# A change to a kernel

A Trainium2 kernel in raw Bass. Each change is traced through the code before it is run; then its result is given, and at the end why.

## The inputs

From the reference program:

~~~python
kernel_name = 'mk_gnn_resnorm_d1_gnn_r8_119b18'
_drawn_inputs = setup_inputs
def setup_inputs(seed: int=0):
    np.random.seed(seed)
    _w = jnp.asarray
    def _rec_inputs():
        import jax
        import jax.numpy as jnp
        _gk = jax.random.key(seed)
        x = -0.0003713 + 1 * jax.random.normal(jax.random.fold_in(_gk, 1), (12500, 128), jnp.float32)
        _s = jax.random.randint(jax.random.fold_in(_gk, 2), (100000,), 0, 12500, jnp.int32)
        _d = jax.random.randint(jax.random.fold_in(_gk, 3), (100000,), 0, 12500, jnp.int32)
        _loop = jnp.arange(12500, dtype=jnp.int32)
        src = jnp.concatenate([_s, _d, _loop])
        dst = jnp.concatenate([_d, _s, _loop])
        _o = jnp.argsort(dst, stable=True)
        src = src[_o]
        dst = dst[_o]
        edge_type_8 = jax.random.randint(jax.random.fold_in(_gk, 12), (212500,), 0, 8, jnp.int32)
        return (x, src, dst, edge_type_8)
    x, src, dst, edge_type_8 = _rec_inputs()
    def _L0_gnn_setup():
        import jax, jax.numpy as jnp
        import numpy as np
        N_NODES = 12500
        N_EDGES = 75000
        HID = 128
        N_ETYPES = 8
        key = jax.random.key(seed)
        ks = jax.random.split(key, 10)
        s = 1.0 / np.sqrt(HID)
        return {'h': jax.random.normal(ks[0], (N_NODES, HID), dtype=jnp.float32), 'edge_index': jax.random.randint(ks[1], (2, N_EDGES), 0, N_NODES, dtype=jnp.int64), 'edge_type': jax.random.randint(ks[2], (N_EDGES,), 0, N_ETYPES, dtype=jnp.int64), 'message_W': jax.random.uniform(ks[3], (N_ETYPES, HID, HID), jnp.float32, -s, s), 'message_b': jax.random.uniform(ks[4], (N_ETYPES, HID), jnp.float32, -s, s), 'gru_w_ih': jax.random.uniform(ks[5], (3 * HID, HID), jnp.float32, -s, s), 'gru_w_hh': jax.random.uniform(ks[6], (3 * HID, HID), jnp.float32, -s, s), 'gru_b_ih': jax.random.uniform(ks[7], (3 * HID,), jnp.float32, -s, s), 'gru_b_hh': jax.random.uniform(ks[8], (3 * HID,), jnp.float32, -s, s)}
    _L0_gnn_all = _L0_gnn_setup()
    _L0_gnn_in = {k: v for k, v in _L0_gnn_all.items() if k in ('message_W', 'message_b', 'gru_w_ih', 'gru_w_hh', 'gru_b_ih', 'gru_b_hh')}
    del _L0_gnn_all
    return {'x': x, 'src': src, 'dst': dst, 'edge_type_8': edge_type_8, 'L0_gnn_message_W': _L0_gnn_in['message_W'], 'L0_gnn_message_b': _L0_gnn_in['message_b'], 'L0_gnn_gru_w_ih': _L0_gnn_in['gru_w_ih'], 'L0_gnn_gru_w_hh': _L0_gnn_in['gru_w_hh'], 'L0_gnn_gru_b_ih': _L0_gnn_in['gru_b_ih'], 'L0_gnn_gru_b_hh': _L0_gnn_in['gru_b_hh']}
def setup_inputs(seed=0):
    import zlib
    import numpy as np
    out = dict(_drawn_inputs(seed))
    spreads = {}
    factors = {'L0_gnn_gru_b_ih': 4.308, 'L0_gnn_gru_b_hh': 5.666}
    for name, (base, spread) in spreads.items():
        noise = np.random.default_rng([zlib.crc32(name.encode()), seed]).standard_normal(out[name].shape)
        drawn = base * np.exp(spread * noise) if base else spread * noise
        out[name] = jnp.asarray(drawn.astype(out[name].dtype))
    for name, factor in factors.items():
        out[name] = (out[name] * factor).astype(out[name].dtype)
    return out
~~~

## The kernel

This version passes the check below. Parts that the changes do not touch are left out, as marked.

~~~python
from contextlib import ExitStack
import concourse.bass as bass
from concourse import mybir
P = 128
F32 = mybir.dt.float32
BF16 = mybir.dt.bfloat16
I32 = mybir.dt.int32
ALU = mybir.AluOpType
ACT = mybir.ActivationFunctionType
AX = mybir.AxisListType.X
EPS = 1e-5
NEWTON = 3
def gnn_kernel(nc, x, src, dst, etype, w_msg, b_msg, w_ih, w_hh, b_ih, b_hh, out):
    ds = bass.ds
    NODES, HID = x.shape
# ... lines 16 to 18 left out
    NODE_TILES = -(-NODES // P)
    ROUND = -(-TILES // NODE_TILES)
    GROUPS = (6, 6, 5)
    START = (0, 6, 12)
    SPAN = 16
    WINDOW = 64
    LAG = 2
    LAST = TILES - (NODE_TILES - 1) * ROUND
    LAST_GROUPS = 2
    assert sum(GROUPS) == ROUND and LAST == GROUPS[0] + GROUPS[1] and HID == P
    BLOCKS = -(-TILES // P)
# ... lines 30 to 34 left out
    NODE_LAST = NODES - (NODE_TILES - 1) * P
    GATE = 3 * HID
# ... lines 37 to 39 left out
    PARTS = 3
    acc = nc.dram_tensor("message_rows", (ACC_ROWS, HID), F32, kind="Internal").ap()
    ctx = ExitStack()
    with ctx:
        def sb(name, shape, dt=F32):
            return ctx.enter_context(nc.sbuf_tensor(name, shape, dt))
        def pb(name):
            return ctx.enter_context(nc.psum_tensor(name, [P, 512], F32))
        def sem(name):
            return ctx.enter_context(nc.semaphore(name))
        dst_rows = sb("dst_rows", [P, BLOCKS, P], I32)
        src_rows = sb("src_rows", [P, BLOCKS, P], I32)
        type_rows = sb("type_rows", [P, BLOCKS, P], I32)
        src_f = sb("src_f", [P, BLOCKS, P])
# ... lines 54 to 59 left out
        first_dst = sb("first_dst", [1, ROW], I32)
        offset = sb("offset", [1, ROW], I32)
        round_dst = sb("round_dst", [NODE_TILES, ROUND], I32)
        round_off = sb("round_off", [NODE_TILES, ROUND])
        round_rise = sb("round_rise", [NODE_TILES, ROUND])
        bound = sb("bound", [1, NODE_TILES], I32)
# ... lines 66 to 70 left out
        fits = sb("fits", [1, 1], I32)
        ident = sb("ident", [P, P])
        ones = sb("ones", [P, P])
        row0 = sb("row0", [P, P])
        earlier = sb("earlier", [P, P])
        iota_i = sb("iota_i", [P, SPAN], I32)
        iota_f = sb("iota_f", [P, SPAN])
        spare_i = sb("spare_i", [P, 1], I32)
        spare_f = sb("spare_f", [P, 1])
        w_type = sb("w_type", [P, TYPES, HID])
        b_type = sb("b_type", [P, HID])
        b_wide = sb("b_wide", [P, TYPES * HID])
        w_ih_rows = sb("w_ih_rows", [P, 3, HID])
        w_hh_rows = sb("w_hh_rows", [P, 3, HID])
        w_ih_T = sb("w_ih_T", [P, GATE])
        w_hh_T = sb("w_hh_T", [P, GATE])
        bi_row = sb("bi_row", [1, GATE])
        bh_row = sb("bh_row", [1, GATE])
# ... lines 89 to 91 left out
        bias_parts = sb("bias_parts", [P, 512], BF16)
        rows012 = sb("rows012", [P, P], BF16)
        zeros_f = sb("zeros_f", [P, 512])
        idx = sb("idx", [P, ROUND], I32)
        rows = sb("rows", [P, ROUND, HID])
        rest = [sb(f"rest{c}", [P, n, HID]) for c, n in enumerate(GROUPS)]
        parts = [sb(f"parts{c}", [P, n, PARTS, HID], BF16) for c, n in enumerate(GROUPS)]
        node_mask = [sb(f"node_mask{c}", [P, n, SPAN], BF16) for c, n in enumerate(GROUPS)]
        type_mask = [sb(f"type_mask{c}", [P, n, P], BF16) for c, n in enumerate(GROUPS)]
        onehot = [sb(f"onehot{c}", [P, n, SPAN, TYPES], BF16) for c, n in enumerate(GROUPS)]
# ... lines 102 to 127 stand in the diff
        g_idx = sb("g_idx", [P, 1], I32)
        g_col = sb("g_col", [P, 1])
        g_wide = g_square[0]
        g_types = sb("g_types", [P, TYPES])
        g_rows = sb("g_rows", [P, HID])
# ... lines 133 to 138 left out
        g_row = sb("g_row", [P, 1], I32)
        g_msg = g_square[4]
        g_sum = g_square[5]
        g_acc = sb("g_acc", [P, HID])
# ... lines 143 to 150 stand in the diff
        src_in = sem("src_in")
        type_in = sem("type_in")
        weights_in = sem("weights_in")
        consts = sem("consts")
# ... lines 155 to 158 left out
        src0_turned = sem("src0_turned")
# ... lines 160 to 169 left out
        turned_copied = sem("turned_copied")
        bad_ready = sem("bad_ready")
        bad_summed = sem("bad_summed")
        fits_ready = sem("fits_ready")
        gathered = [sem(f"gathered{k}") for k in range(ROUND)]
        hi_ready = [sem(f"hi_ready{c}") for c in range(3)]
        rest_ready = [sem(f"rest_ready{c}") for c in range(3)]
# ... lines 177 to 182 left out
        tiles_done = [sem(f"tiles_done{c}") for c in range(3)]
        sums_read = [sem(f"sums_read{c}") for c in range(3)]
        sums_copied = [sem(f"sums_copied{c}") for c in range(3)]
        applied = sem("applied")
        window_added = [sem(f"window_added{c}") for c in range(2)]
        added = sem("added")
        x_in = sem("x_in")
        x_kept = sem("x_kept")
        xt_ready = sem("xt_ready")
# ... lines 192 to 198 stand in the diff
        d_ready = sem("d_ready")
        zd_ready = sem("zd_ready")
        h_ready = sem("h_ready")
        y_ready = sem("y_ready")
        stats_ready = sem("stats_ready")
        mv_ready = sem("mv_ready")
        root_step = [sem(f"root_step{n}") for n in range(3 + 3 * NEWTON)]
        out_ready = sem("out_ready")
        out_stored = sem("out_stored")
# ... lines 208 to 221 left out
        g_added = sem("g_added")
        g_acc_in = sem("g_acc_in")
        g_acc_turned = sem("g_acc_turned")
# ... lines 225 to 230 stand in the diff
        def load_flag(engine):
            engine.wait_ge(fits_ready, 1)
            return nc.values_load(fits[0:1, 0:1], engines=[engine.engine], min_val=0, max_val=1,
# ... lines 234 to 239 stand in the diff
            for r in range(LAG + 2):
                body(r, False)
            with engine.Fori(LAG + 2, NODE_TILES - 2) as r:
# ... lines 243 to 249 left out
        def wait_used(engine, semaphore, count):
            if not (isinstance(count, int) and count == 0):
                engine.wait_ge(semaphore, count)
        @block.sync
        def _(sp):
            def load_rows(tile, values, done):
                whole = (BLOCKS - 1) * P * P
                sp.dma_start(tile[:, 1:BLOCKS - 1, :],
                             values[P * P:whole].rearrange("(b p e) -> p b e", p=P, e=P)).then_inc(done, 16)
                sp.dma_start(tile[0:FULL, BLOCKS - 1, :],
                             values[whole:whole + FULL * P].rearrange("(p e) -> p e", e=P)).then_inc(done, 16)
                sp.dma_start(tile[FULL:FULL + 1, BLOCKS - 1, 0:REST],
                             values[EDGES - REST:EDGES].rearrange("(p e) -> p e", p=1)).then_inc(done, 16)
            sp.dma_start(src_rows[:, 0, :], src[0:P * P].rearrange("(p e) -> p e", e=P)).then_inc(src0_in, 16)
            sp.dma_start(dst_rows[:, 0, :], dst[0:P * P].rearrange("(p e) -> p e", e=P)).then_inc(dst_in, 16)
            sp.wait_ge(filled, N_FILLED)
            load_rows(dst_rows, dst, dst_in)
            load_rows(src_rows, src, src_in)
            sp.dma_start(type_rows[:, 0, :], etype[0:P * P].rearrange("(p e) -> p e", e=P)).then_inc(type_in, 16)
            load_rows(type_rows, etype, type_in)
            sp.wait_ge(zeroed, N_ZEROED)
            sp.dma_start(w_ih_rows[:, :, :], w_ih.rearrange("(a p) h -> p a h", p=P)).then_inc(weights_in, 16)
            sp.dma_start(w_hh_rows[:, :, :], w_hh.rearrange("(a p) h -> p a h", p=P)).then_inc(weights_in, 16)
            sp.dma_start(w_type[:, :, :], w_msg.rearrange("t h d -> h t d")).then_inc(weights_in, 16)
            sp.dma_start(b_type[0:TYPES, :], b_msg).then_inc(weights_in, 16)
# ... lines 275 to 287 stand in the diff
                    sp.dma_start(bias_parts[n:n + 1, :], bias_part[n][0:1, :]).then_inc(bias_in, 16)
# ... lines 289 to 308 stand in the diff
            nc.gpsimd.memset(ones[:], 1.0).then_inc(consts, 1)
            nc.gpsimd.iota(iota_i[:], pattern=[[1, SPAN]], base=0, channel_multiplier=0).then_inc(consts, 1)
            nc.gpsimd.iota(bound[:], pattern=[[P, NODE_TILES]], base=-P * (LAG - 1),
# ... lines 312 to 314 left out
            nc.gpsimd.affine_select(out=ident[:], in_=ident[:], compare_op=ALU.not_equal, fill=1.0, base=0,
# ... lines 316 to 318 left out
            def gather_group(due, c):
                pool.wait_ge(idx_ready[c], due)
                for k in range(START[c], START[c] + GROUPS[c]):
                    nc.gpsimd.indirect_dma_start(
                        out=rows[:, k, :], out_offset=None, in_=x[:, :],
                        in_offset=bass.IndirectOffsetOnAxis(ap=idx[:, k:k + 1], axis=0),
                    ).then_inc(gathered[k], 16)
            nc.gpsimd.memset(messages_T[:, 0:ZERO_A], 0.0).then_inc(messages_zero, 1)
# ... lines 327 to 329 left out
            with pool.If(flag):
                with pool.Fori(2, NODE_TILES) as due:
                    for c in range(3):
                        pool.wait_ge(fits_ready, 1)
# ... lines 334 to 336 left out
            with pool.Else():
                pool.wait_ge(messages_zero, N_MESSAGES_ZERO)
                nc.gpsimd.dma_start(acc.rearrange("(p r) d -> p (r d)", p=P), messages_T[:, :]).then_inc(g_added, 16)
                pool.wait_ge(g_added, 16)
                with pool.Fori(1, TILES + 1) as due:
                    pool.wait_ge(fits_ready, 1)
# ... lines 343 to 347 left out
                    pool.wait_ge(fits_ready, 1)
                    pool.wait_ge(g_sum_copied, due)
                    nc.gpsimd.indirect_dma_start(
                        out=acc[:, :], out_offset=bass.IndirectOffsetOnAxis(ap=g_row[:, 0:1], axis=0),
                        in_=g_sum[:, :], in_offset=None, compute_op=ALU.add,
                    ).then_inc(g_added, 16)
                    pool.wait_ge(g_added, (due + 1) * 16)
        @block.scalar
        def _(act):
            act.wait_ge(src0_in, 16)
# ... lines 358 to 364 stand in the diff
                act.dma_start(first_dst[0:1, 0:TILES],
                              dst[0:EDGES:P].rearrange("(p e) -> p e", p=1)).then_inc(first_in, 16)
                lot = (NODE_TILES - 2) * ROUND * P
# ... lines 368 to 374 left out
            nc.scalar.activation(src_f[:, 1:BLOCKS, :], src_rows[:, 1:BLOCKS, :], ACT.Copy).then_inc(src_f_ready, 1)
            def next_indices(r, c):
                a = r * ROUND + START[c]
                nc.scalar.activation(idx[:, START[c]:START[c] + GROUPS[c]], src_T[:, ds(a, GROUPS[c])],
                                     ACT.Copy).then_inc(idx_ready[c], 1)
            def hi_part(r, c):
                for k in range(START[c], START[c] + GROUPS[c]):
                    act.wait_ge(gathered[k], (r + 1) * 16)
                wait_used(act, tiles_done[c], r)
                nc.scalar.activation(parts[c][:, :, 0, :], rows[:, START[c]:START[c] + GROUPS[c], :],
                                     ACT.Copy).then_inc(hi_ready[c], 1)
            def mid_part(r, c, more):
                act.wait_ge(rest_ready[c], r + 1)
                nc.scalar.activation(parts[c][:, :, 1, :], rest[c][:, :, :], ACT.Copy).then_inc(mid_ready[c], 1)
                if more:
                    next_indices(r + 1, c)
            def copy_turned(first, last):
                for n in range(first, last):
                    a, b0, nb = TURNS[n]
                    act.wait_ge(turned, n + 1)
                    nc.scalar.activation((src_T, rel_T, type_T)[a][:, b0 * P:(b0 + nb) * P],
                                         agg[n % 3][:, 0:nb * P], ACT.Copy).then_inc(turned_copied, 1)
# ... lines 397 to 399 left out
            nc.scalar.activation(type_f[:, :, :], type_rows[:, :, :], ACT.Copy).then_inc(type_f_ready, 1)
            hi_part(0, 0)
            copy_turned(per_index, per_index + 2)
            act.wait_ge(turned_copied, 1)
            mid_part(0, 0, True)
# ... lines 405 to 411 stand in the diff
            nc.scalar.activation(messages_T[:, ZERO_A:ZERO_B].rearrange("p (n w) -> p n w", w=P),
                                 zeros_f[:, 0:P].unsqueeze(1).broadcast_to([P, (ZERO_B - ZERO_A) // P, P]),
                                 ACT.Copy).then_inc(messages_zero, 1)
            def zero_banks(c):
                nc.scalar.activation(agg[c][:, :], zeros_f[:, :], ACT.Copy)
                return nc.scalar.activation(cnt[c % 2][:, 0:WINDOW], zeros_f[:, 0:WINDOW], ACT.Copy)
            def copy_sums(r, c):
                act.wait_ge(tiles_done[c], r + 1)
                wait_used(act, applied, r)
                nc.scalar.activation(sums[:, :, c, :],
                                     agg[c][:, :].rearrange("p (n t) -> p t n", t=TYPES), ACT.Copy)
                nc.scalar.activation(counts[:, c, :], cnt[c % 2][:, 0:WINDOW], ACT.Copy).then_inc(sums_read[c], 1)
# ... lines 424 to 443 stand in the diff
                finish_rz(j)
                finish_n(j)
            def round_(r, last):
                def more(c):
                    return not last and (c < LAST_GROUPS or not isinstance(r, int) or r + 1 < NODE_TILES - 1)
# ... lines 449 to 453 left out
                if since(r, LAG + 1):
                    finish_rz(r - LAG - 1)
                if since(r, 1):
                    mid_part(r, 1, more(1))
                if since(r, LAG + 1):
                    finish_n(r - LAG - 1)
# ... lines 460 to 463 left out
                if since(r, LAG):
                    finish_copies(r - LAG, (added, r))
                if not last:
                    mid_part(r, 2, more(2))
                if since(r, LAG):
                    keep_x(r - LAG)
            flag = load_flag(act)
            with act.If(flag):
                act.wait_ge(turned_copied, len(TURNS))
                zero_banks(0)
                zero_banks(1)
                nc.scalar.activation(agg[2][:, :], zeros_f[:, :], ACT.Copy).then_inc(banks_zero, 1)
# ... lines 476 to 483 stand in the diff
                    act.wait_ge(g_turned, n + 1)
                    nc.scalar.activation(g_dst_T[:, n * 512:n * 512 + nb * P], agg[n % 3][:, 0:nb * P],
                                         ACT.Copy).then_inc(g_turned_copied, 1)
                with act.Fori(0, TILES) as i:
                    act.wait_ge(g_xt_ready, i + 1)
                    nc.scalar.activation(g_rows_T[:, :], agg[0][:, 0:P], ACT.Copy).then_inc(g_xt_copied, 1)
                    act.wait_ge(g_sum_ready, i + 1)
                    nc.scalar.activation(g_sum[:, :], msg[:, 0:HID], ACT.Copy).then_inc(g_sum_copied, 1)
                with act.Fori(0, NODE_TILES) as j:
                    act.wait_ge(g_acc_turned, j + 1)
                    nc.scalar.activation(messages_T[:, ds(j * P, P)], agg[0][:, 0:P], ACT.Copy).then_inc(g_acc_copied, 1)
                each_node_tile(act, lambda j: finish(j, (g_acc_copied, NODE_TILES)))
        @block.vector
        def _(dve):
            steps = [0]
            def step(ins):
# ... lines 500 to 510 left out
            nc.vector.memset(bias_parts[:], 0.0).then_inc(zeroed, 1)
# ... lines 512 to 514 left out
            step(nc.vector.memset(row0[:], 0.0))
            nc.vector.memset(row0[0:1, :], 1.0).then_inc(zeroed, 1)
            step(nc.vector.memset(rows012[:], 0.0))
            nc.vector.memset(rows012[0:PARTS, :], 1.0).then_inc(zeroed, 1)
            step(nc.vector.memset(extremes[:], 0.0))
            nc.vector.memset(messages_T[:, ZERO_B:ACC_ROWS], 0.0).then_inc(messages_zero, 1)
            def check_spans():
                dve.wait_ge(dst_in, 64)
                nc.vector.tensor_tensor(rel_f[:, :, :], dst_rows[:, :, :],
                                        dst_rows[:, :, 0:1].broadcast_to([P, BLOCKS, P]), ALU.subtract).then_inc(rel_ready, 1)
# ... lines 525 to 531 left out
                step(last)
                nc.vector.tensor_scalar(bad[:, 0:3], extremes[:, 0:3], float(SPAN - 1), None, ALU.is_gt)
# ... lines 534 to 552 left out
            def decide():
                dve.wait_ge(bad_summed, 1)
                step(nc.vector.tensor_reduce(bad_sum[0:1, 0:1], cnt[0][0:1, 0:10], AX, ALU.add))
                nc.vector.tensor_scalar(fits[0:1, 0:1], bad_sum[0:1, 0:1], 0.5, None, ALU.is_lt).then_inc(fits_ready, 1)
# ... lines 557 to 563 left out
            def split_bias():
# ... lines 565 to 574 left out
                bias_step(nc.vector.tensor_tensor(bias_rest[0:1, :], gate_bias[0:1, :], bias_part[0][0:1, :], ALU.subtract))
                bias_step(nc.vector.tensor_copy(bias_part[1][0:1, :], bias_rest[0:1, :]))
                nc.vector.tensor_tensor(bias_part[2][0:1, :], bias_rest[0:1, :], bias_part[1][0:1, :],
                                        ALU.subtract).then_inc(bias_split, 1)
            def rest_part(r, c):
                dve.wait_ge(hi_ready[c], r + 1)
                wait_used(dve, lo_ready[c], r)
                nc.vector.tensor_tensor(rest[c][:, :, :], rows[:, START[c]:START[c] + GROUPS[c], :],
                                        parts[c][:, :, 0, :], ALU.subtract).then_inc(rest_ready[c], 1)
            def lo_part(r, c):
                dve.wait_ge(mid_ready[c], r + 1)
                nc.vector.tensor_tensor(parts[c][:, :, 2, :], rest[c][:, :, :],
                                        parts[c][:, :, 1, :], ALU.subtract).then_inc(lo_ready[c], 1)
# ... lines 588 to 593 left out
            step(nc.vector.tensor_copy(spare_f[:, :], spare_i[:, :]))
# ... lines 595 to 597 left out
            def masks(r, c):
                n, a = GROUPS[c], r * ROUND + START[c]
                wait_used(dve, tiles_done[c], r)
                nc.vector.tensor_tensor(
                    node_mask[c][:, :, :], rel_T[:, ds(a, n)].unsqueeze(2).broadcast_to([P, n, SPAN]),
                    iota_f[:, :].unsqueeze(1).broadcast_to([P, n, SPAN]), ALU.is_equal).then_inc(node_mask_ready[c], 1)
                nc.vector.tensor_tensor(
                    type_mask[c][:, :, 0:TYPES], type_T[:, ds(a, n)].unsqueeze(2).broadcast_to([P, n, TYPES]),
# ... lines 606 to 609 left out
                nc.vector.tensor_tensor(
                    onehot[c][:, :, :, :], node_mask[c][:, :, :].unsqueeze(3).broadcast_to([P, n, SPAN, TYPES]),
                    type_mask[c][:, :, 0:TYPES].unsqueeze(2).broadcast_to([P, n, SPAN, TYPES]),
                    ALU.mult).then_inc(onehot_ready[c], 1)
            def add_messages(r, groups=3):
                nodes = [nc.values_load(first_dst[0:1, ds(r * ROUND + START[c], 1)], engines=[dve.engine],
                                        min_val=0, max_val=NODES - 1,
                                        skip_runtime_bounds_check_because="a dst of a real edge")
                         for c in range(groups)]
                dve.wait_ge(applied, r + 1)
                for c, node in enumerate(nodes):
                    ins = nc.vector.tensor_tensor(messages_T[:, ds(node, WINDOW)], messages_T[:, ds(node, WINDOW)],
                                                  msg[:, c * WINDOW:(c + 1) * WINDOW], ALU.add)
                    if c < groups - 1:
# ... lines 624 to 670 stand in the diff
            def round_(r, last):
                if since(r, 1):
                    rest_part(r, 0)
                    masks(r, 1)
                    lo_part(r, 0)
                    rest_part(r, 1)
                if since(r, LAG + 1):
                    finish_pre(r - LAG - 1)
# ... lines 679 to 682 left out
                if since(r, 1):
                    add_messages(r - 1)
                if since(r, LAG + 1):
                    finish_out(r - LAG - 1)
# ... lines 687 to 693 left out
            with dve.If(flag):
                dve.wait_ge(turned_copied, len(TURNS))
                for c in range(3):
# ... lines 697 to 707 stand in the diff
                split_bias()
                dve.wait_ge(g_turned_copied, 4)
                STEPS = 6 + TYPES
                with dve.Fori(0, TILES) as i:
# ... lines 712 to 717 left out
                    nc.vector.tensor_copy(g_idx[:, :], src_T[:, ds(i, 1)]).then_inc(g_idx_ready, 1)
                    g(nc.vector.tensor_copy(g_col[:, :], g_dst_T[:, ds(i, 1)]))
                    nc.vector.tensor_copy(g_wide[:, :], g_col[:, 0:1].broadcast_to([P, P])).then_inc(g_wide_ready, 1)
                    g(nc.vector.tensor_tensor(g_types[:, :], type_T[:, ds(i, 1)].broadcast_to([P, TYPES]),
                                              iota_f[:, 0:TYPES], ALU.is_equal))
                    dve.wait_ge(g_xt_ready, i + 1)
                    g(nc.vector.tensor_scalar(g_same[:, :], agg[1][:, 0:P], g_col[:, 0:1], None, ALU.is_equal))
                    g(nc.vector.tensor_tensor(g_before[:, :], g_same[:, :], earlier[:, :], ALU.mult))
                    g(nc.vector.tensor_reduce(g_n[:, :], g_before[:, :], AX, ALU.add))
                    nc.vector.tensor_scalar(g_first[:, :], g_n[:, :], 0.5, None, ALU.is_lt)
                    g(nc.vector.tensor_tensor(g_rise[:, :], g_col[:, :], spare_f[:, :], ALU.subtract))
                    nc.vector.scalar_tensor_tensor(out=g_row[:, :], in0=g_rise[:, :], scalar=g_first[:, 0:1],
                                                   in1=spare_f[:, :], op0=ALU.mult, op1=ALU.add)
                    dve.wait_ge(g_prod_ready, i + 1)
                    g(nc.vector.tensor_scalar(g_msg[:, :], agg[2][:, 0:HID], g_types[:, 0:1], None, ALU.mult))
                    for t in range(1, TYPES):
                        bank = agg[2] if t < 4 else cnt[0]
                        ins = nc.vector.scalar_tensor_tensor(
                            out=g_msg[:, :], in0=bank[:, t % 4 * HID:(t % 4 + 1) * HID], scalar=g_types[:, t:t + 1],
                            in1=g_msg[:, :], op0=ALU.mult, op1=ALU.add)
# ... lines 738 to 740 left out
                    assert done[0] + 1 == STEPS
                    dve.wait_ge(g_step, (i + 1) * STEPS)
                    nc.vector.tensor_copy(g_types[:, 0:1], g_n[:, 0:1]).then_inc(g_msg_ready, 1)
                each_node_tile(dve, finish)
        @block.tensor
# ... lines 746 to 752 stand in the diff
                pe.wait_ge((src_f_ready, rel_ready, type_f_ready)[a], 1)
                for b in range(nb):
                    last = nc.tensor.transpose(agg[n % 3][:, b * P:(b + 1) * P],
                                               (src_f, rel_f, type_f)[a][:, b0 + b, :], ident[:, :])
                last.then_inc(turned, 1)
                if n == 3:
# ... lines 759 to 765 stand in the diff
            pe.wait_ge(turned_copied, len(TURNS) + 2)
            pe.wait_ge(zeroed, N_ZEROED)
            pe.wait_ge(offset_ready, 1)
            def sum_tiles(r, c):
                n, a = GROUPS[c], r * ROUND + START[c]
                counts_bank = cnt[c % 2]
                _, offs = nc.values_load_multi_w_load_instructions(
                    offset[0:1, ds(a, n)], engines=[pe.engine], min_val=0, max_val=WINDOW - SPAN,
                    skip_runtime_bounds_check_because="checked on the chip before this path is taken")
                if isinstance(r, int) and r == 0:
# ... lines 776 to 784 left out
                for k in range(n):
                    nc.tensor.matmul(counts_bank[:, ds(offs[k], SPAN)], type_mask[c][:, k, :], node_mask[c][:, k, :],
                                     start=False, stop=True, skip_group_check=True)
                    for part in range(PARTS):
                        last = nc.tensor.matmul(agg[c][:, ds(offs[k] * TYPES, SPAN * TYPES)],
                                                parts[c][:, k, part, :],
# ... lines 791 to 793 left out
            def apply_weights(r, groups=3):
                pe.wait_ge(sums_copied[groups - 1], r + 1)
                wait_used(pe, added, r)
                out_cols = msg[:, 0:groups * WINDOW]
                nc.tensor.matmul(out_cols, b_type[:, :], counts[:, 0:groups, :].rearrange("p c n -> p (c n)"),
                                 start=True, stop=False)
                for t in range(TYPES):
                    last = nc.tensor.matmul(out_cols, w_type[:, t, :], sums[:, t, 0:groups, :].rearrange("p c n -> p (c n)"),
# ... lines 802 to 820 stand in the diff
            def round_(r, last):
                if since(r, 1):
                    apply_weights(r - 1)
                if since(r, LAG):
                    turn_x(r - LAG)
# ... lines 826 to 829 left out
                if since(r, LAG):
                    make_gates(r - LAG)
            flag = load_flag(pe)
# ... lines 833 to 840 stand in the diff
                    if n == 3:
                        pe.wait_ge(g_turned_copied, 1)
                    for b in range(4 * n, min(4 * n + 4, BLOCKS)):
                        last = nc.tensor.transpose(agg[n % 3][:, (b % 4) * P:(b % 4 + 1) * P], rel_f[:, b, :], ident[:, :])
                    last.then_inc(g_turned, 1)
                pe.wait_ge(g_turned_copied, 4)
                with pe.Fori(0, TILES) as i:
                    pe.wait_ge(g_wide_ready, i + 1)
                    nc.tensor.transpose(agg[1][:, 0:P], g_wide[:, :], ident[:, :])
                    pe.wait_ge(g_gathered, (i + 1) * 16)
                    nc.tensor.transpose(agg[0][:, 0:P], g_rows[:, :], ident[:, :]).then_inc(g_xt_ready, 1)
                    pe.wait_ge(g_xt_copied, i + 1)
                    for h, bank in enumerate((agg[2], cnt[0])):
                        cols = slice(h * 4 * HID, (h + 1) * 4 * HID)
                        nc.tensor.matmul(bank[:, :], row0[:, :], b_wide[:, cols], start=True, stop=False)
                        last = nc.tensor.matmul(bank[:, :], g_rows_T[:, :],
# ... lines 857 to 860 left out
                    nc.tensor.matmul(msg[:, 0:HID], g_same[:, :], g_msg[:, :], start=True, stop=True).then_inc(g_sum_ready, 1)
                def turn_acc(j):
                    pe.wait_ge(g_acc_in, (j + 1) * 16)
                    wait_used(pe, g_acc_copied, j)
                    nc.tensor.transpose(agg[0][:, 0:P], g_acc[:, :], ident[:, :]).then_inc(g_acc_turned, 1)
                each_node_tile(pe, turn_acc)
                pe.wait_ge(g_acc_copied, NODE_TILES)
                each_node_tile(pe, finish)
# ... lines 869 to 885 left out
~~~

## The check

Each version is built for the chip and then run in the instruction-level simulator with its race detector on. The run must end, and the outputs must be finite and agree with the reference within bounds. A version can fail by a data race, a semaphore race, a deadlock, NaN or inf, wrong values, a read of memory that it has not written, or a refusal by the build. The simulator fills memory that was never written with NaN and refuses most reads of bytes that still belong to an earlier tile.

## Change 1, to the kernel above

~~~diff
--- before.py
+++ after.py
@@ -102,26 +102,34 @@
         sums = sb("sums", [P, TYPES, 3, WINDOW])
         counts = sb("counts", [P, 3, WINDOW])
         messages_T = sb("messages_T", [P, ACC_ROWS])
-        x_next = sb("x_next", [P, HID])
-        x_tile = sb("x_tile", [P, HID])
-        x_T = sb("x_T", [P, P])
-        messages = sb("messages", [P, P])
-        rz = sb("rz", [P, 2 * HID])
-        t_rh = sb("t_rh", [P, HID])
-        t_pre = sb("t_pre", [P, HID])
-        t_n = sb("t_n", [P, HID])
-        t_d = sb("t_d", [P, HID])
-        t_zd = sb("t_zd", [P, HID])
-        t_h = sb("t_h", [P, HID])
-        t_y = sb("t_y", [P, HID])
-        stats = sb("stats", [P, nc.vector.BN_STATS_DIM])
-        mean_var = sb("mean_var", [P, nc.vector.BN_AGGR_DIM])
-        var_eps = sb("var_eps", [P, 1])
-        half_bits = sb("half_bits", [P, 1], I32)
-        root_a = sb("root_a", [P, 1])
-        root_b = sb("root_b", [P, 1])
-        rstd = sb("rstd", [P, 1])
-        out_tile = sb("out_tile", [P, HID])
+        def squares(tile, n):
+            return [tile[:, k * P:(k + 1) * P] for k in range(n)]
+        free = (squares(rows[:, START[2]:, :].rearrange("p n d -> p (n d)"), GROUPS[2])
+                + squares(rest[2][:, :, :].rearrange("p n d -> p (n d)"), GROUPS[2])
+                + squares(parts[2][:, :, :, :].rearrange("p n a d -> p (n a d)").bitcast(F32), 3))
+        x_next = [sb("x_next", [P, HID]), free[0]]
+        x_tile = [sb("x_tile", [P, HID]), free[0]]
+        x_T = [sb("x_T", [P, P]), free[1]]
+        messages = [sb("messages", [P, P]), free[2]]
+        out_tile = [sb("out_tile", [P, HID]), free[3]]
+        t_y = [sb("t_y", [P, HID]), free[4]]
+        reset = [sb("reset", [P, HID]), free[5]]
+        update = [sb("update", [P, HID]), free[6]]
+        t_rh = [sb("t_rh", [P, HID]), free[7]]
+        t_pre = [sb("t_pre", [P, HID]), free[8]]
+        t_n = [sb("t_n", [P, HID]), free[9]]
+        t_d = [sb("t_d", [P, HID]), free[10]]
+        t_zd = [sb("t_zd", [P, HID]), free[11]]
+        t_h = [sb("t_h", [P, HID]), free[12]]
+        def two(name, cols, dt=F32):
+            return [sb(f"{name}{s}", [P, cols], dt) for s in range(2)]
+        stats = two("stats", nc.vector.BN_STATS_DIM)
+        mean_var = two("mean_var", nc.vector.BN_AGGR_DIM)
+        var_eps = two("var_eps", 1)
+        half_bits = two("half_bits", 1, I32)
+        root_a = two("root_a", 1)
+        root_b = two("root_b", 1)
+        rstd = two("rstd", 1)
         g_dst_T = src_f[:, :, :].rearrange("p b e -> p (b e)")
         g_square = [onehot[c][:, :, :, :].rearrange("p n s t -> p (n s t)").bitcast(F32)[:, k * P:(k + 1) * P]
                     for c in range(2) for k in range(3)]
@@ -143,8 +151,8 @@
         agg = [pb(f"agg{c}") for c in range(3)]
         cnt = [pb(f"cnt{c}") for c in range(2)]
         msg = pb("msg")
-        gates = pb("gates")
-        xt = pb("xt")
+        gates = [pb("gates"), agg[2]]
+        xt = [pb("xt"), cnt[1]]
         filled = sem("filled")
         dst_in = sem("dst_in")
         first_in = sem("first_in")
@@ -192,7 +200,8 @@
         xt_copied = sem("xt_copied")
         messages_copied = sem("messages_copied")
         gates_ready = sem("gates_ready")
-        rz_ready = sem("rz_ready")
+        reset_ready = sem("reset_ready")
+        update_ready = sem("update_ready")
         rh_ready = sem("rh_ready")
         pre_ready = sem("pre_ready")
         n_ready = sem("n_ready")
@@ -225,6 +234,8 @@
         g_acc_copied = sem("g_acc_copied")
         block = ctx.enter_context(nc.Block())
         TURNS = [(a, b0, min(4, BLOCKS - b0)) for a in range(3) for b0 in range(0, BLOCKS, 4)]
+        PAIR = (NODE_TILES - 2, NODE_TILES - 1)
+        assert LAG == 2
         N_FILLED = 5
         N_CONSTS = 6
         N_ZEROED = 5
@@ -234,6 +245,8 @@
                                   skip_runtime_bounds_check_because="it is a product of comparisons")
         def groups_of(last):
             return range(LAST_GROUPS if last else 3)
+        def of(j):
+            return int(isinstance(j, int) and j == NODE_TILES - 1)
         def since(r, first):
             return not isinstance(r, int) or r >= first
         def each_round(engine, body):
@@ -275,13 +288,13 @@
             sp.dma_start(b_wide[0:1, :], b_msg.rearrange("(o t) d -> o (t d)", o=1)).then_inc(weights_in, 16)
             sp.dma_start(bi_row[0:1, :], b_ih.rearrange("(o n) -> o n", o=1)).then_inc(weights_in, 16)
             sp.dma_start(bh_row[0:1, :], b_hh.rearrange("(o n) -> o n", o=1)).then_inc(weights_in, 16)
-            def load_x(j, n=P):
-                wait_used(sp, x_kept, j)
-                sp.dma_start(x_next[0:n, :], x[ds(j * P, n), :]).then_inc(x_in, 16)
-            def store_out(j, n=P):
+            def load_x(j, n=P, own=False):
+                wait_used(sp, x_kept, 0 if own else j)
+                sp.dma_start(x_next[own][0:n, :], x[ds(j * P, n), :]).then_inc(x_in, 16)
+            def store_out(j, n=P, own=False):
                 sp.wait_ge(out_ready, j + 1)
-                sp.dma_start(out[ds(j * P, n), :], out_tile[0:n, :]).then_inc(out_stored, 16)
-            def node_tiles():
+                sp.dma_start(out[ds(j * P, n), :], out_tile[own][0:n, :]).then_inc(out_stored, 16)
+            def node_tiles(own):
                 load_x(0)
                 sp.wait_ge(bias_split, 1)
                 for n in range(PARTS):
@@ -289,20 +302,22 @@
                 with sp.Fori(0, NODE_TILES - 2) as j:
                     load_x(j + 1)
                     store_out(j)
-                load_x(NODE_TILES - 1, NODE_LAST)
+                if own:
+                    sp.wait_ge(rest_ready[2], NODE_TILES - 1)
+                load_x(NODE_TILES - 1, NODE_LAST, own)
                 store_out(NODE_TILES - 2)
-                store_out(NODE_TILES - 1, NODE_LAST)
+                store_out(NODE_TILES - 1, NODE_LAST, own)
                 sp.wait_ge(out_stored, 16 * NODE_TILES)
             flag = load_flag(sp)
             with sp.If(flag):
-                node_tiles()
+                node_tiles(own=True)
             with sp.Else():
                 sp.wait_ge(g_added, 16 * (TILES + 1))
                 def load_acc(j):
                     wait_used(sp, g_acc_copied, j)
                     sp.dma_start(g_acc[:, :], acc[ds(j * P, P), :]).then_inc(g_acc_in, 16)
                 each_node_tile(sp, load_acc)
-                node_tiles()
+                node_tiles(own=False)
         @block.gpsimd
         def _(pool):
             nc.gpsimd.memset(ident[:], 0.0).then_inc(consts, 1)
@@ -358,7 +373,7 @@
             nc.scalar.activation(src_f[:, 0, :], src_rows[:, 0, :], ACT.Copy).then_inc(src0_f_ready, 1)
             act.wait_ge(src0_turned, 1)
             for c in range(3):
-                nc.scalar.activation(idx[:, START[c]:START[c] + GROUPS[c]], xt[:, START[c]:START[c] + GROUPS[c]],
+                nc.scalar.activation(idx[:, START[c]:START[c] + GROUPS[c]], xt[0][:, START[c]:START[c] + GROUPS[c]],
                                      ACT.Copy).then_inc(idx_ready[c], 1)
             with nc.allow_non_contiguous_dma(reason="the first dst of every edge tile, once"):
                 act.wait_ge(filled, N_FILLED)
@@ -405,7 +420,7 @@
             copy_turned(per_index + 2, len(TURNS))
             hi_part(0, 1)
             act.wait_ge(turned, len(TURNS) + 2)
-            nc.scalar.activation(w_ih_T[:, :], gates[:, 0:GATE], ACT.Copy).then_inc(turned_copied, 1)
+            nc.scalar.activation(w_ih_T[:, :], gates[0][:, 0:GATE], ACT.Copy).then_inc(turned_copied, 1)
             nc.scalar.activation(w_hh_T[:, :], msg[:, 0:GATE], ACT.Copy).then_inc(turned_copied, 1)
             mid_part(0, 1, True)
             act.wait_ge(zeroed, 1)
@@ -424,20 +439,25 @@
                 act.wait_ge(sums_read[c], r + 1)
                 zero_banks(c).then_inc(sums_copied[c], 1)
             def finish_copies(j, nodes_added):
+                s = of(j)
                 act.wait_ge(xt_ready, j + 1)
-                wait_used(act, gates_ready, j)
-                nc.scalar.activation(x_T[:, :], xt[:, 0:P], ACT.Copy).then_inc(xt_copied, 1)
+                if not s:
+                    wait_used(act, gates_ready, j)
+                nc.scalar.activation(x_T[s][:, :], xt[s][:, 0:P], ACT.Copy).then_inc(xt_copied, 1)
                 act.wait_ge(*nodes_added)
-                nc.scalar.activation(messages[:, :], messages_T[:, ds(j * P, P)], ACT.Copy).then_inc(messages_copied, 1)
+                nc.scalar.activation(messages[s][:, :], messages_T[:, ds(j * P, P)], ACT.Copy).then_inc(messages_copied, 1)
             def keep_x(j):
                 wait_used(act, out_ready, j)
-                nc.scalar.activation(x_tile[:, :], x_next[:, :], ACT.Copy).then_inc(x_kept, 1)
+                nc.scalar.activation(x_tile[0][:, :], x_next[0][:, :], ACT.Copy).then_inc(x_kept, 1)
             def finish_rz(j):
+                s = of(j)
                 act.wait_ge(gates_ready, j + 1)
-                nc.scalar.activation(rz[:, :], gates[:, 0:2 * HID], ACT.Sigmoid).then_inc(rz_ready, 1)
+                nc.scalar.activation(reset[s][:, :], gates[s][:, 0:HID], ACT.Sigmoid).then_inc(reset_ready, 1)
+                nc.scalar.activation(update[s][:, :], gates[s][:, HID:2 * HID], ACT.Sigmoid).then_inc(update_ready, 1)
             def finish_n(j):
+                s = of(j)
                 act.wait_ge(pre_ready, j + 1)
-                nc.scalar.activation(t_n[:, :], t_pre[:, :], ACT.Tanh).then_inc(n_ready, 1)
+                nc.scalar.activation(t_n[s][:, :], t_pre[s][:, :], ACT.Tanh).then_inc(n_ready, 1)
             def finish(j, nodes_added):
                 finish_copies(j, nodes_added)
                 keep_x(j)
@@ -476,8 +496,13 @@
                 each_round(act, round_)
                 finish_rz(NODE_TILES - LAG - 1)
                 finish_n(NODE_TILES - LAG - 1)
-                for j in range(NODE_TILES - LAG, NODE_TILES):
-                    finish(j, (added, NODE_TILES))
+                for j in PAIR:
+                    finish_copies(j, (added, NODE_TILES))
+                keep_x(PAIR[0])
+                for j in PAIR:
+                    finish_rz(j)
+                for j in PAIR:
+                    finish_n(j)
             with act.Else():
                 for n in range(4):
                     nb = min(4, BLOCKS - 4 * n)
@@ -624,47 +649,76 @@
                         ins.then_inc(window_added[c], 1)
                         dve.wait_ge(window_added[c], r + 1)
                 ins.then_inc(added, 1)
-            def inverse_root(j):
-                nc.vector.tensor_scalar(var_eps[:, :], mean_var[:, 1:2], EPS, None, ALU.add).then_inc(root_step[0], 1)
-                dve.wait_ge(root_step[0], j + 1)
-                nc.vector.tensor_scalar(half_bits[:, :], var_eps[:, :].bitcast(I32), 1, None,
-                                        ALU.logical_shift_right).then_inc(root_step[1], 1)
-                dve.wait_ge(root_step[1], j + 1)
-                nc.vector.tensor_scalar(rstd[:, :].bitcast(I32), half_bits[:, :], -1.0, float(0x5F3759DF),
-                                        ALU.mult, ALU.add).then_inc(root_step[2], 1)
-                dve.wait_ge(root_step[2], j + 1)
-                for n in range(NEWTON):
-                    nc.vector.scalar_tensor_tensor(out=root_a[:, :], in0=rstd[:, :], scalar=rstd[:, 0:1], in1=var_eps[:, :],
-                                                   op0=ALU.mult, op1=ALU.mult).then_inc(root_step[3 + 3 * n], 1)
-                    dve.wait_ge(root_step[3 + 3 * n], j + 1)
-                    nc.vector.tensor_scalar(root_b[:, :], root_a[:, :], -0.5, 1.5, ALU.mult, ALU.add).then_inc(root_step[4 + 3 * n], 1)
-                    dve.wait_ge(root_step[4 + 3 * n], j + 1)
-                    nc.vector.tensor_tensor(rstd[:, :], rstd[:, :], root_b[:, :], ALU.mult).then_inc(root_step[5 + 3 * n], 1)
-                    dve.wait_ge(root_step[5 + 3 * n], j + 1)
-            def finish_pre(j):
-                dve.wait_ge(rz_ready, j + 1)
-                nc.vector.tensor_tensor(t_rh[:, :], rz[:, 0:HID], gates[:, 3 * HID:4 * HID], ALU.mult).then_inc(rh_ready, 1)
-                dve.wait_ge(rh_ready, j + 1)
-                nc.vector.tensor_tensor(t_pre[:, :], t_rh[:, :], gates[:, 2 * HID:3 * HID], ALU.add).then_inc(pre_ready, 1)
-            def finish_out(j):
-                dve.wait_ge(n_ready, j + 1)
-                nc.vector.tensor_tensor(t_d[:, :], x_tile[:, :], t_n[:, :], ALU.subtract).then_inc(d_ready, 1)
-                dve.wait_ge(d_ready, j + 1)
-                nc.vector.tensor_tensor(t_zd[:, :], t_d[:, :], rz[:, HID:2 * HID], ALU.mult).then_inc(zd_ready, 1)
-                dve.wait_ge(zd_ready, j + 1)
-                nc.vector.tensor_tensor(t_h[:, :], t_zd[:, :], t_n[:, :], ALU.add).then_inc(h_ready, 1)
-                dve.wait_ge(h_ready, j + 1)
-                nc.vector.tensor_tensor(t_y[:, :], t_h[:, :], x_tile[:, :], ALU.add).then_inc(y_ready, 1)
-                dve.wait_ge(y_ready, j + 1)
-                nc.vector.bn_stats(stats[:, :], t_y[:, :]).then_inc(stats_ready, 1)
-                dve.wait_ge(fits_ready, 1)
-                dve.wait_ge(stats_ready, j + 1)
-                nc.vector.bn_aggr(mean_var[:, :], stats[:, :]).then_inc(mv_ready, 1)
-                dve.wait_ge(mv_ready, j + 1)
-                inverse_root(j)
-                wait_used(dve, out_stored, j * 16)
-                nc.vector.tensor_scalar(out_tile[:, :], t_y[:, :], mean_var[:, 0:1], rstd[:, 0:1],
-                                        ALU.subtract, ALU.mult).then_inc(out_ready, 1)
+            def newton_start(j, step):
+                s = of(j)
+                if step == 0:
+                    return nc.vector.tensor_scalar(var_eps[s][:, :], mean_var[s][:, 1:2], EPS, None, ALU.add)
+                if step == 1:
+                    return nc.vector.tensor_scalar(half_bits[s][:, :], var_eps[s][:, :].bitcast(I32), 1, None,
+                                                   ALU.logical_shift_right)
+                return nc.vector.tensor_scalar(rstd[s][:, :].bitcast(I32), half_bits[s][:, :], -1.0, float(0x5F3759DF),
+                                               ALU.mult, ALU.add)
+            def newton_step(j, step):
+                s = of(j)
+                if step == 0:
+                    return nc.vector.scalar_tensor_tensor(out=root_a[s][:, :], in0=rstd[s][:, :], scalar=rstd[s][:, 0:1],
+                                                          in1=var_eps[s][:, :], op0=ALU.mult, op1=ALU.mult)
+                if step == 1:
+                    return nc.vector.tensor_scalar(root_b[s][:, :], root_a[s][:, :], -0.5, 1.5, ALU.mult, ALU.add)
+                return nc.vector.tensor_tensor(rstd[s][:, :], rstd[s][:, :], root_b[s][:, :], ALU.mult)
+            def inverse_root(js):
+                for n in range(3 + 3 * NEWTON):
+                    for j in js:
+                        if n > 0:
+                            dve.wait_ge(root_step[n - 1], j + 1)
+                        (newton_start if n < 3 else newton_step)(j, n % 3).then_inc(root_step[n], 1)
+            def finish_pre(*js):
+                for j in js:
+                    s = of(j)
+                    dve.wait_ge(reset_ready, j + 1)
+                    nc.vector.tensor_tensor(t_rh[s][:, :], reset[s][:, :], gates[s][:, 3 * HID:4 * HID],
+                                            ALU.mult).then_inc(rh_ready, 1)
+                for j in js:
+                    s = of(j)
+                    dve.wait_ge(rh_ready, j + 1)
+                    nc.vector.tensor_tensor(t_pre[s][:, :], t_rh[s][:, :], gates[s][:, 2 * HID:3 * HID],
+                                            ALU.add).then_inc(pre_ready, 1)
+            def finish_out(*js):
+                for j in js:
+                    s = of(j)
+                    dve.wait_ge(n_ready, j + 1)
+                    nc.vector.tensor_tensor(t_d[s][:, :], x_tile[s][:, :], t_n[s][:, :], ALU.subtract).then_inc(d_ready, 1)
+                for j in js:
+                    s = of(j)
+                    dve.wait_ge(d_ready, j + 1)
+                    dve.wait_ge(update_ready, j + 1)
+                    nc.vector.tensor_tensor(t_zd[s][:, :], t_d[s][:, :], update[s][:, :], ALU.mult).then_inc(zd_ready, 1)
+                for j in js:
+                    s = of(j)
+                    dve.wait_ge(zd_ready, j + 1)
+                    nc.vector.tensor_tensor(t_h[s][:, :], t_zd[s][:, :], t_n[s][:, :], ALU.add).then_inc(h_ready, 1)
+                for j in js:
+                    s = of(j)
+                    dve.wait_ge(h_ready, j + 1)
+                    nc.vector.tensor_tensor(t_y[s][:, :], t_h[s][:, :], x_tile[s][:, :], ALU.add).then_inc(y_ready, 1)
+                for j in js:
+                    s = of(j)
+                    dve.wait_ge(y_ready, j + 1)
+                    nc.vector.bn_stats(stats[s][:, :], t_y[s][:, :]).then_inc(stats_ready, 1)
+                for j in js:
+                    s = of(j)
+                    dve.wait_ge(fits_ready, 1)
+                    dve.wait_ge(stats_ready, j + 1)
+                    nc.vector.bn_aggr(mean_var[s][:, :], stats[s][:, :]).then_inc(mv_ready, 1)
+                dve.wait_ge(mv_ready, js[-1] + 1)
+                inverse_root(js)
+                for j in js:
+                    s = of(j)
+                    dve.wait_ge(root_step[2 + 3 * NEWTON], j + 1)
+                    if not s:
+                        wait_used(dve, out_stored, j * 16)
+                    nc.vector.tensor_scalar(out_tile[s][:, :], t_y[s][:, :], mean_var[s][:, 0:1], rstd[s][:, 0:1],
+                                            ALU.subtract, ALU.mult).then_inc(out_ready, 1)
             def finish(j):
                 finish_pre(j)
                 finish_out(j)
@@ -697,11 +751,11 @@
                     masks(0, c)
                 dve.wait_ge(messages_zero, N_MESSAGES_ZERO)
                 each_round(dve, round_)
-                add_messages(NODE_TILES - 1, LAST_GROUPS)
                 finish_pre(NODE_TILES - LAG - 1)
                 finish_out(NODE_TILES - LAG - 1)
-                for j in range(NODE_TILES - LAG, NODE_TILES):
-                    finish(j)
+                add_messages(NODE_TILES - 1, LAST_GROUPS)
+                finish_pre(*PAIR)
+                finish_out(*PAIR)
             with dve.Else():
                 dve.wait_ge(turned_copied, len(TURNS))
                 nc.vector.tensor_copy(rel_f[:, :, :], dst_rows[:, :, :]).then_inc(g_dst_f, 1)
@@ -746,7 +800,7 @@
         def _(pe):
             pe.wait_ge(consts, N_CONSTS)
             pe.wait_ge(src0_f_ready, 1)
-            nc.tensor.transpose(xt[:, 0:P], src_f[:, 0, :], ident[:, :]).then_inc(src0_turned, 1)
+            nc.tensor.transpose(xt[0][:, 0:P], src_f[:, 0, :], ident[:, :]).then_inc(src0_turned, 1)
             for n, (a, b0, nb) in enumerate(TURNS):
                 if n >= 3:
                     pe.wait_ge(turned_copied, n - 2)
@@ -759,7 +813,7 @@
                     pe.wait_ge(bad_ready, 1)
                     nc.tensor.matmul(cnt[0][:, 0:10], ones[:, :], bad[:, :], start=True, stop=True).then_inc(bad_summed, 1)
             pe.wait_ge(weights_in, 7 * 16)
-            for bank, w in ((gates, w_ih_rows), (msg, w_hh_rows)):
+            for bank, w in ((gates[0], w_ih_rows), (msg, w_hh_rows)):
                 for a in range(3):
                     last = nc.tensor.transpose(bank[:, a * P:(a + 1) * P], w[:, a, :], ident[:, :])
                 last.then_inc(turned, 1)
@@ -802,19 +856,24 @@
                                             start=False, stop=t == TYPES - 1)
                 last.then_inc(applied, 1)
             def turn_x(j):
+                s = of(j)
                 pe.wait_ge(x_in, (j + 1) * 16)
-                wait_used(pe, xt_copied, j)
-                nc.tensor.transpose(xt[:, 0:P], x_next[:, :], ident[:, :]).then_inc(xt_ready, 1)
+                if not s:
+                    wait_used(pe, xt_copied, j)
+                nc.tensor.transpose(xt[s][:, 0:P], x_next[s][:, :], ident[:, :]).then_inc(xt_ready, 1)
             def make_gates(j):
-                wait_used(pe, pre_ready, j)
+                s = of(j)
+                if not s:
+                    wait_used(pe, pre_ready, j)
                 if isinstance(j, int) and j == 0:
                     pe.wait_ge(bias_in, PARTS * 16)
-                nc.tensor.matmul(gates[:, :], rows012[:, :], bias_parts[:, :], start=True, stop=False)
+                out_cols = gates[s]
+                nc.tensor.matmul(out_cols[:, :], rows012[:, :], bias_parts[:, :], start=True, stop=False)
                 pe.wait_ge(xt_copied, j + 1)
-                nc.tensor.matmul(gates[:, 0:2 * HID], x_T[:, :], w_hh_T[:, 0:2 * HID], start=False, stop=False)
-                nc.tensor.matmul(gates[:, 3 * HID:4 * HID], x_T[:, :], w_hh_T[:, 2 * HID:GATE], start=False, stop=False)
+                nc.tensor.matmul(out_cols[:, 0:2 * HID], x_T[s][:, :], w_hh_T[:, 0:2 * HID], start=False, stop=False)
+                nc.tensor.matmul(out_cols[:, 3 * HID:4 * HID], x_T[s][:, :], w_hh_T[:, 2 * HID:GATE], start=False, stop=False)
                 pe.wait_ge(messages_copied, j + 1)
-                nc.tensor.matmul(gates[:, 0:GATE], messages[:, :], w_ih_T[:, :], start=False, stop=True).then_inc(gates_ready, 1)
+                nc.tensor.matmul(out_cols[:, 0:GATE], messages[s][:, :], w_ih_T[:, :], start=False, stop=True).then_inc(gates_ready, 1)
             def finish(j):
                 turn_x(j)
                 make_gates(j)
@@ -833,8 +892,10 @@
             with pe.If(flag):
                 each_round(pe, round_)
                 apply_weights(NODE_TILES - 1, LAST_GROUPS)
-                for j in range(NODE_TILES - LAG, NODE_TILES):
-                    finish(j)
+                for j in PAIR:
+                    turn_x(j)
+                for j in PAIR:
+                    make_gates(j)
             with pe.Else():
                 pe.wait_ge(g_dst_f, 1)
                 for n in range(4):
~~~

### Trace

1. The diff, in order.
- Buffers: x_next, x_tile, x_T, messages, out_tile, t_y and the t_* tiles become pairs. Slot 1 lies in free[0..12], views of rows group 2, rest[2] and parts[2]. rz splits into reset and update. The small statistics get two copies.
- PSUM: `gates = [pb("gates"), agg[2]]`, `xt = [pb("xt"), cnt[1]]`.
- Semaphores: rz_ready becomes reset_ready and update_ready. `PAIR` and `of(j)` are new.
- SP: load_x and store_out take `own`. The last load waits on rest_ready[2] instead of x_kept.
- ACT: finish_copies, finish_rz and finish_n are indexed by s, and the tail runs over the pair.
- DVE: finish_pre, finish_out and inverse_root interleave a pair. add_messages(97) moves behind finish_out(95).
- PE: turn_x and make_gates are indexed by s, and the tail becomes two loops.

2. Numbers. NODES = 12500 gives NODE_TILES = 98. TILES = 1661, ROUND = 17, LAST = 1661 - 97*17 = 12. PAIR = (96, 97). NODE_LAST = 84. Only j = 97 as an int gives s = 1.

3. View sizes. rows group 2 has 5 squares (free[0..4]) and rest[2] has 5 (free[5..9]). parts[2] has 5*3*128 = 1920 bf16 = 960 fp32 per partition, and three squares need 384. All 13 indices exist. New SBUF is about reset and update minus rz plus tiny columns, so growth is small.

4. Is rows group 2 dead when load_x(97) writes free[0]? The last group-2 use is round 96, because the last round has only groups 0 and 1. `sp.wait_ge(rest_ready[2], NODE_TILES - 1)` asks for 97, which is rest_part(96, 2), the last reader of rows. hi_part(96, 2) precedes it through hi_ready. more(2) is false at r = 96, since 97 < 97 fails, so no further group-2 indices are made. The rest_ready wait closes this.

5. Rows 84 to 127 of x_next[1] are not loaded for tile 97. They hold gathered x rows, which are finite, and the store takes only 84 rows. The gathers are ordered before SP's load through hi_ready and rest_ready. No unwritten read.

6. rest[2] and parts[2] as reset[1], update[1], t_rh, t_d and so on. ACT writes reset[1] after gates_ready 98. PE reaches that after apply_weights(96), which waits on sums_copied[2] for 97, after tiles_done[2] of round 96. Their readers finished before then, provided sum_tiles(96, 2) takes lo_ready (its wait is in omitted lines).

7. PSUM aliases. cnt[1] is last used by group 1 of round 97. ACT's `zero_banks(c).then_inc(sums_copied[c], 1)` reaches 98 and apply_weights(97, 2) waits for sums_copied[1] >= 98 before turn_x(97). agg[2] was zeroed for sums_copied[2] = 97, awaited in apply_weights(96). With these orders the slot-1 paths of `turn_x` and `make_gates` may skip their reuse waits because each is used once.

8. Deadlock? DVE runs finish_pre(95) and finish_out(95), then add_messages(97). finish_pre(95) needs gates_ready 96, from make_gates(95) in PE round 97, and ACT's finish_rz(95) comes before its wait for added = 98. PE's apply_weights(97) wants added 97, given in DVE round 97. SP's store_out(95) wants out_ready 96, which does not need tile 96 or 97. No cycle.

9. Newton chain. For n = 1, `dve.wait_ge(root_step[n - 1], j + 1)` is 97 for tile 96 and 98 for tile 97, one increment each in DVE order. Slots are separate. mv_ready waits for js[-1] + 1 = 98, which covers both. The output waits on root_step[11].

10. What went with rz_ready? pre_ready formerly implied that ACT had read both gate halves. Now `dve.wait_ge(reset_ready, j + 1)` covers only the first. Can make_gates(j + 1) overwrite gates[0] under the update Sigmoid? In a middle round, ACT's mid_part(r, 1) follows finish_rz(r - 3), and PE's group sums seem to need it before make_gates(r - 2); those PE lines are omitted. In the tail, turn_x(97) needs x_in 98*16, and that load follows SP's wait on out_ready 96, whose chain includes update_ready 96. In the Else path no such edge shows, but random edges give spans near 8 nodes, so that path is not expected.

11. The same split has ACT reading `gates[s][:, HID:2 * HID]` while DVE reads `gates[s][:, 3 * HID:4 * HID]`, one bank and the same quadrants. The Trainium skill's PSUM page says two engines on one bank and quadrant collide on the chip, reads with reads included. Nothing orders these two reads. The hazard on the chip is real from the first finish_rz; whether the simulator reports two reads as a conflict is not shown.

12. The x_in counts. SP's Fori ends with j = 95: load_x(96) after x_kept >= 96, then store_out(95) after out_ready >= 96. Next come rest_ready[2] >= 97 and load_x(97, 84, True), where `wait_used(sp, x_kept, 0 if own else j)` emits no wait. Formerly x_kept >= 97 stood there: keep_x(96) follows xt_ready 97, which follows PE's x_in >= 97*16, so load 96 was complete and observed.

13. Does another edge order load 96 before load 97? out_ready 96 comes from finish_out(95), fed by gates, x_tile and messages of tile 95. rest_ready[2] = 97 belongs to the edge rounds. Neither depends on x_next[0] receiving tile 96. PE first looks at it in turn_x(96), after its loop. So both DMAs can be in flight on x_in.

14. turn_x(96) waits for 97*16 = 1552. Before load 96 the count is 1536. Load 96 may give 10 and load 97 six, making 1552 with part of x_next[0] stale. The Trainium skill's DMA page states that two in-flight DMAs sharing one semaphore can pass a wait this way, and that completion is not FIFO per issuing engine. The wait can be met by different increments.

15. Does out_stored suffer likewise? Stores 96 and 97 may overlap, but the only later wait is 16*98, the full total. DVE's wait of 96*16 for tile 96 comes before out_ready 97, so before store 96. Sound.

16. Weighing. The x_in overlap is a structural semaphore race, met at the tail. The read-read bank overlap in step 11 comes earlier if the checker counts reads. In time, load 96 probably lands during the long DVE chain of finish_out(95), so a check that follows only observed timing would pass it. The expected first failure is the semaphore race on x_in.

Verdict before the run: it fails with a semaphore race (chance of passing: 35 in 100).

### Result

The version failed with a data race.

~~~text
PsumBankConflict: PSUM bank conflict (core 0): DVE READ(gates) and the earlier Activation READ(gates) both use PSUM bank 6, partitions 0-31, and nothing orders them: the earlier instruction is Activation instruction #102 and engine DVE is only synchronized with Activation instructions through #101.
Prior Instruction I-612 : ACT Activation out=[dt.float32@update_set:[[128, 128], [1, 128]]] in=[dt.float32@gates_set+128:[[512, 128], [1, 128]], 0, 1, 0] func=ActivationFunctionType.Sigmoid  update:S[update_ready]++1
Current Instruction I-1222 : DVE TensorTensor wait:S[reset_ready]>=1 out=[dt.float32@t_rh_set:[[128, 128], [1, 128]]] in=[dt.float32@reset_set:[[128, 128], [1, 128]], dt.float32@gates_set+384:[[512, 128], [1, 128]]] op=AluOpType.mult  update:S[rh_ready]++1
~~~

## Trying a fix

Step 11 found this fault: I-612 is the update Sigmoid, I-1222 the `t_rh` product waiting only on `reset_ready`, both on bank 6. `finish_pre` must also wait on `update_ready`, which restores step 10's edge through `pre_ready`. Steps 12 to 14's `x_in` overlap needs SP's own wait.

~~~diff
--- before.py
+++ after.py
@@ -305,4 +305,5 @@
                 if own:
                     sp.wait_ge(rest_ready[2], NODE_TILES - 1)
+                    sp.wait_ge(x_in, 16 * (NODE_TILES - 1))
                 load_x(NODE_TILES - 1, NODE_LAST, own)
                 store_out(NODE_TILES - 2)
@@ -677,4 +678,5 @@
                     s = of(j)
                     dve.wait_ge(reset_ready, j + 1)
+                    dve.wait_ge(update_ready, j + 1)
                     nc.vector.tensor_tensor(t_rh[s][:, :], reset[s][:, :], gates[s][:, 3 * HID:4 * HID],
                                             ALU.mult).then_inc(rh_ready, 1)
~~~

The product now starts after both Sigmoids have read `gates`, and `pre_ready` covers both reads before PE writes the bank again. Loads 0 to 96 give 97*16 on `x_in`, so SP's wait can be met and load 97 follows every increment that `turn_x(96)` counts. Neither wait closes a cycle. The remaining risk is the reuse of group 2's buffers and banks, part of which rests on left-out waits. Chance of passing: 85 in 100.

The patched version passed the check.

The patched version passed: both reads of the tile's gates bank now end before `t_rh` starts. That cures the fault, not only the check; it was not run on a chip. It gives up the overlap of the update Sigmoid with `t_rh`, and of loads 96 and 97. No run tested the `x_in` wait alone. A separate semaphore for load 97, awaited by `turn_x(97)`, would mend that race too and keep the loads' overlap.

## Why change 1 failed

The deciding rule is in the Trainium skill's PSUM page: two engines must not be on one bank and quadrant together, reads against reads and disjoint columns included. Before the change one Sigmoid over `gates[:, 0:2 * HID]` raised `rz_ready`, and DVE waited for that. On a chip, overlapping reads raise `PSUM_COLLISION` and mostly return wrong data, so the values can be wrong whenever the two reads overlap.

The trace in hindsight. Step 11 had the fault, but left it open with "whether the simulator reports two reads as a conflict is not shown". Step 16 then ranked it below the `x_in` race on an "if the checker counts reads". The rule that step 11 cites includes reads against reads, and the run reported the PSUM bank conflict as a data race; the verdict's semaphore race was the wrong kind of failure. The pair occurs at the first node tile, long before the tail, so it should have come first by the trace's own ranking.

Steps 12 to 14 stand on the printed lines: without the `x_kept` wait, load 97's increments are ordered neither after the wait in `turn_x(96)` nor after the increments it needs. The first run stopped earlier, so this second fault was never shown by a run. In the patched version SP waits for loads 0 to 96 before it issues load 97.

Step 10 rightly saw that `reset_ready` no longer covers the second half. In the patched version `pre_ready` orders that overwrite too, in both paths.

To carry over. When one PSUM access is split into two with separate semaphores, check that every access of another engine to the same bank and quadrant is ordered before or after each of the two, even if it needs only the first result and touches other columns.
